# A change to a kernel

A Trainium2 kernel in Tile for eight cores. Each change is traced through the code before it is run; then its result is given, and at the end why.

## The inputs

From the reference program:

~~~python
kernel_name = 'mk_flamingo_gated_d1_seqx_r4_2a0895'
~~~

The reference program's inputs, by name, type and shape, before any split over the cores:

~~~text
x: bfloat16 [4, 512, 256]
ctx_1024: bfloat16 [4, 64, 256]
g_xattn: bfloat16 [1]
g_ffn: bfloat16 [1]
L0_xattn_Wq: bfloat16 [256, 1024]
L0_xattn_Wk: bfloat16 [256, 1024]
L0_xattn_Wv: bfloat16 [256, 1024]
L0_xattn_Wo: bfloat16 [1024, 256]
L0_xattn_bo: bfloat16 [256]
L0_ffn_W1: bfloat16 [8, 256, 1024]
L0_ffn_b1: bfloat16 [8, 1024]
L0_ffn_W2: bfloat16 [8, 1024, 256]
L0_ffn_b2: bfloat16 [8, 256]
L0_ffn_gate_W: bfloat16 [256, 8]
L0_ffn_shared_W: bfloat16 [256, 256]
L0_ffn_shared_b: bfloat16 [256]
L0_ffn_gamma: bfloat16 [256]
L0_ffn_beta: bfloat16 [256]
~~~

## The kernel

This version passes the check below.

~~~python
from concourse import mybir
import concourse.bass as bass
from concourse.libnrt import PhysicalAddress, get_dma_mask_from_physical
from concourse.replica_groups import logical_to_physical_core_id
dt = mybir.dt
ALU = mybir.AluOpType
AF = mybir.ActivationFunctionType
AX = mybir.AxisListType
BF, FH, F32 = dt.bfloat16, dt.float16, dt.float32
SUM_LO, SUM_HI = 0.0625, 32768.0
C = 112
E, D, H = 8, 256, 1024
PAD = 12
FIRST = 3
MARK = 128
TC = 80
FROM = (0, C - TC)
LAST = (slice(0, 128), slice(128, 256))
LIMIT = C
CORES = ("core_a", "core_b", "hbm")
def input_shard_spec():
    return {"x": (None, CORES, None)}
def kernel(tc, ins, outs):
    nc = tc.nc
    with tc.tile_pool(name="sb", bufs=1) as sb, tc.psum_pool(name="ps", bufs=5) as ps, \
            tc.psum_pool(name="psa", bufs=1) as psa, tc.tile_pool(name="rot", bufs=2) as rot:
        body(tc, nc, ins, outs[0], sb, ps, psa, rot)
def body(tc, nc, ins, out, sb, ps, psa, rot):
    V, S, G, PE = nc.vector, nc.scalar, nc.gpsimd, nc.tensor
    def bank(dtype=F32):
        return ps.tile([128, 512 if dtype == F32 else 1024], dtype, name="bank")
    accs = psa.tile([128, 3 * 512], F32, name="accs")
    acc = [accs[:, 384 + 512 * t:640 + 512 * t] for t in range(2)]
    with tc.manual_schedule():
        x_sb = sb.tile([128, 2, D], BF, name="x_sb")
        ctx = sb.tile([128, 2, D], BF, name="ctx")
        wq = sb.tile([128, 2, 1024], BF, name="wq")
        wk = sb.tile([128, 2, 1024], BF, name="wk")
        wv = sb.tile([128, 2, 1024], BF, name="wv")
        wo = sb.tile([128, 8, D], BF, name="wo")
        gw = sb.tile([128, 2, E], BF, name="gw")
        b1r = sb.tile([66, 128], BF, name="b1r")
        b2z = sb.tile([128, D], BF, name="b2z")
        cT = sb.tile([128, 256], BF, name="cT")
        sw = sb.tile([128, 2, D], BF, name="sw")
        w1 = [sb.tile([128, 2, H], BF, name=f"w1_{e}") for e in range(E)]
        w2 = [sb.tile([128, 8, D], BF, name=f"w2_{e}") for e in range(E)]
        y7 = sb.tile([C + E, D], BF, name="y7")
        gam_b = sb.tile([128, D], BF, name="gam_b")
        bet_b = sb.tile([128, D], BF, name="bet_b")
        eps = sb.tile([128, 1], F32, name="eps")
        every = sb.tile([128, 2, 8, D], BF, name="every")
        junk = sb.tile([128, 4], F32, name="junk")
        V.memset(eps[:], 1e-5)
        S.activation(junk[:, 0:1], eps[:], AF.Sqrt)
        SP = nc.sync
        SP.dma_start(out=ctx[:], in_=ins["ctx_1024"].rearrange("(t b) s d -> (b s) t d", t=2))
        SP.dma_start(out=x_sb[:], in_=ins["x"].rearrange("(t b) s d -> (b s) t d", t=2))
        for lo, hi in ((0, 256), (256, 512), (512, 1024)):
            SP.dma_start(out=wk[:, :, lo:hi], in_=ins["L0_xattn_Wk"][:, lo:hi].rearrange("(k p) n -> p k n", p=128))
        SP.dma_start(out=wq[:], in_=ins["L0_xattn_Wq"].rearrange("(k p) n -> p k n", p=128))
        gb = sb.tile([128, 2 + D], BF, name="gb")
        for z in (gb, b2z):
            G.memset(z[:], 0.0)
        SP.dma_start(out=gb[0:1, 0:1], in_=ins["g_xattn"].rearrange("(o n) -> o n", o=1))
        SP.dma_start(out=gb[0:1, 1:2], in_=ins["g_ffn"].rearrange("(o n) -> o n", o=1))
        SP.dma_start(out=gb[0:1, 2:2 + D], in_=ins["L0_xattn_bo"].rearrange("(o n) -> o n", o=1))
        SP.dma_start(out=wv[:], in_=ins["L0_xattn_Wv"].rearrange("(k p) n -> p k n", p=128))
        SP.dma_start(out=gw[:], in_=ins["L0_ffn_gate_W"].rearrange("(k p) n -> p k n", p=128))
        SP.dma_start(out=wo[:], in_=ins["L0_xattn_Wo"].rearrange("(k p) n -> p k n", p=128))
        SP.dma_start(out=b1r[0:64, :], in_=ins["L0_ffn_b1"].rearrange("e (m p) -> (e m) p", p=128))
        SP.dma_start(out=b1r[64:66, :], in_=ins["L0_ffn_shared_b"].rearrange("(m p) -> m p", p=128))
        def load_w1(e):
            SP.dma_start(out=w1[e][:], in_=ins["L0_ffn_W1"][e].rearrange("(k p) n -> p k n", p=128))
        def load_w2(e):
            SP.dma_start(out=w2[e][:], in_=ins["L0_ffn_W2"][e].rearrange("(m p) n -> p m n", p=128))
        for e in range(5):
            load_w1(e)
            load_w2(e)
            if e == 1:
                SP.dma_start(out=sw[:], in_=ins["L0_ffn_shared_W"].rearrange("(k p) n -> p k n", p=128))
                SP.dma_start(out=b2z[0:E, :], in_=ins["L0_ffn_b2"][:, :])
                SP.dma_start(out=y7[C:C + E, :], in_=ins["L0_ffn_b2"][:, :])
        onesb = sb.tile([128, 512], BF, name="onesb")
        V.memset(onesb[:, 0:256], 1.0)
        V.memset(onesb[:, 256:512], 1.0)
        idf = sb.tile([128, 128], F32, name="idf")
        G.memset(idf[:], 0.0)
        G.affine_select(out=idf[:], in_=idf[:], compare_op=ALU.not_equal, fill=1.0, base=0,
                        pattern=[[-1, 128]], channel_multiplier=1)
        idb = sb.tile([128, 128], BF, name="idb")
        G.tensor_copy(idb[:], idf[:])
        idh = sb.tile([128, 128], FH, name="idh")
        G.tensor_copy(idh[:], idf[:])
        bones = sb.tile([128, 2], FH, name="bones")
        G.memset(bones[:], 0.0)
        G.memset(bones[0:64, 0:1], 1.0)
        G.memset(bones[64:128, 1:2], 1.0)
        mean_b = sb.tile([128, 128], BF, name="mean_b")
        G.memset(mean_b[:], 1.0 / 256.0)
        hid = sb.tile([128, 128], FH, name="hid")
        G.tensor_scalar(out=hid[:], in0=idf[:], scalar1=0.5, scalar2=None, op0=ALU.mult)
        tri = [sb.tile([128, 128], BF, name=f"tri{t}") for t in range(2)]
        for t in range(2):
            G.memset(tri[t][:], (1.0, -1.0)[t])
            G.affine_select(out=tri[t][:], in_=tri[t][:], compare_op=ALU.is_ge, fill=0.0, base=0, pattern=[[1, 128]], channel_multiplier=-1)
            G.affine_select(out=tri[t][:], in_=tri[t][:], compare_op=ALU.not_equal, fill=float(MARK + (0, C - 1)[t]), base=0,
                            pattern=[[1, 128]], channel_multiplier=-1)
        iota1 = sb.tile([128, C], FH, name="iota1")
        G.iota(iota1[:], pattern=[[1, C]], base=MARK, channel_multiplier=0, allow_small_or_imprecise_dtypes=True)
        iotap = sb.tile([128, 1], F32, name="iotap")
        G.iota(iotap[:], pattern=[[0, 1]], base=0, channel_multiplier=1, allow_small_or_imprecise_dtypes=True)
        iota8 = sb.tile([128, E], F32, name="iota8")
        G.iota(iota8[:], pattern=[[1, E]], base=0, channel_multiplier=0, allow_small_or_imprecise_dtypes=True)
        nhalf = sb.tile([128, 4], F32, name="nhalf")
        G.memset(nhalf[:], -0.5)
        for z in (every,):
            G.memset(z[:], 0.0)
        gwf = sb.tile([128, 2, E], F32, name="gwf")
        G.tensor_copy(gwf[:], gw[:])
        wb = bank()
        def warm(n, cols=512):
            for _ in range(n):
                PE.matmul(wb[:, 0:cols], lhsT=onesb[:, 0:128], rhs=onesb[:, 0:cols], start=True, stop=True)
        st1 = sb.tile([128, 2, 6], F32, name="st1")
        mv1 = sb.tile([128, 2, 2], F32, name="mv1")
        sd1 = sb.tile([128, 2], F32, name="sd1")
        rs1 = sb.tile([128, 2], F32, name="rs1")
        xn = sb.tile([128, 2, D], FH, name="xn")
        ctxT = sb.tile([128, 2, 256], BF, name="ctxT")
        xnT = sb.tile([128, 2, 256], FH, name="xnT")
        warm(4, 256)
        warm(2)
        for k in range(2):
            pbc = bank(BF)
            for c in range(2):
                PE.transpose(pbc[:, c * 128:(c + 1) * 128], ctx[:, c, k * 128:(k + 1) * 128], idb[:])
            S.copy(ctxT[:, k, :], pbc[:, 0:256])
        for t in range(2):
            V.bn_stats(out=st1[:, t, :], in_=x_sb[:, t, :])
        for t in range(2):
            V.bn_aggr(out=mv1[:, t, :], in_=st1[:, t, :])
        S.activation(sd1[:], mv1[:, :, 1], AF.Sqrt, bias=eps[:])
        S.activation(junk[:, 1:2], sd1[:, 0:1], AF.Exp, scale=0.0)
        V.reciprocal(rs1[:], sd1[:])
        warm(1, 256)
        pbx = bank(FH)
        for t in range(2):
            V.tensor_scalar(out=xn[:, t, :], in0=x_sb[:, t, :], scalar1=mv1[:, t, 0:1], scalar2=rs1[:, t:t + 1],
                            op0=ALU.subtract, op1=ALU.mult)
        kT = [sb.tile([128, 2, 256], FH, name=f"kT{m}") for m in range(4)]
        qT = [sb.tile([128, 2, 256], FH, name=f"qT{m}") for m in range(4)]
        def proj(w, srcT, dst, scale, lo, hi, between=None):
            for i in range(lo, hi):
                p = bank()
                for mm in range(2):
                    m = 2 * i + mm
                    for k in range(2):
                        PE.matmul(p[:, mm * 256:(mm + 1) * 256], lhsT=w[:, k, m * 128:(m + 1) * 128], rhs=srcT[:, k, :],
                                  start=(k == 0), stop=(k == 1))
                if between:
                    between()
                    between = None
                o = dst[i][:].rearrange("p m n -> p (m n)")
                if i % 2 == 0:
                    S.mul(o, p[:], scale) if scale else S.copy(o, p[:])
                elif scale:
                    V.tensor_scalar_mul(o, p[:], scale)
                else:
                    V.tensor_copy(o, p[:])
        tg = sb.tile([128, 2], F32, name="tg")
        gwc = sb.tile([128, 2, E], F32, name="gwc")
        b1c = sb.tile([128, 66], F32, name="b1c")
        bo_t = sb.tile([128, D], F32, name="bo_t")
        xb = sb.tile([128, 2, D], F32, name="xb")
        proj(wk, ctxT, kT, None, 0, 1)
        def query_T():
            for t in range(2):
                for k in range(2):
                    PE.transpose(pbx[:, k * 256 + t * 128:k * 256 + t * 128 + 128], xn[:, t, k * 128:(k + 1) * 128], idh[:])
            V.tensor_copy(xnT[:].rearrange("p k n -> p (k n)"), pbx[:, 0:512])
        proj(wk, ctxT, kT, None, 1, 2, between=query_T)
        proj(wk, ctxT, kT, None, 2, 4)
        proj(wq, xnT, qT, 0.125, 0, 4)
        def gates():
            pb = bank()
            PE.matmul(pb[:, 0:2 + D], lhsT=onesb[:, 0:128], rhs=gb[:], start=True, stop=True)
            S.activation(tg[:], pb[:, 0:2], AF.Tanh)
            S.activation(bo_t[:], pb[:, 2:2 + D], AF.Copy, scale=tg[:, 0:1])
            for t in range(2):
                G.tensor_tensor(out=xb[:, t, :], in0=x_sb[:, t, :], in1=bo_t[:], op=ALU.add)
        eT = [[sb.tile([128, 4, 128], FH, name=f"eT{t}{u}") for u in range(2)] for t in range(2)]
        vt = [sb.tile([128, 8, 64], FH, name=f"vt{b}") for b in range(4)]
        on = sb.tile([128, 2, 2, 4, 2, 64], FH, name="on")
        oT = sb.tile([128, 2, 2, 4, 128], FH, name="oT")
        rc = sb.tile([128, 2, 2, 4, 2], F32, name="rc")
        x1 = sb.tile([128, 2, D], F32, name="x1")
        def scores(t):
            sg = [bank() for u in range(2)]
            for m in range(4):
                for jj in range(2):
                    for b2 in range(2):
                        b = 2 * t + b2
                        for u in range(2):
                            PE.matmul(sg[u][jj * 64:(jj + 1) * 64, m * 128 + b2 * 64:m * 128 + b2 * 64 + 64],
                                      lhsT=kT[m][u * 64:(u + 1) * 64, jj, b * 64:(b + 1) * 64],
                                      rhs=qT[m][u * 64:(u + 1) * 64, jj, b * 64:(b + 1) * 64], start=True, stop=True)
            for u in range(2):
                S.activation(eT[t][u][:].rearrange("p m n -> p (m n)"), sg[u][:], AF.Exp)
        def values(b, eng):
            pv = bank()
            for jj in range(2):
                for k in range(2):
                    PE.matmul(pv[jj * 64:(jj + 1) * 64, :].rearrange("p (m c) -> p m c", m=4),
                              lhsT=ctxT[:, k, b * 64:(b + 1) * 64],
                              rhs=wv[:, k, :].rearrange("p (m jj c) -> p m jj c", m=4, jj=2)[:, :, jj],
                              start=(k == 0), stop=(k == 1))
            o = vt[b][:].rearrange("p a d -> p (a d)")
            S.copy(o, pv[:]) if eng is S else V.tensor_copy(o, pv[:])
        def sums(t):
            psum = bank()
            pr = psum[:, 0:16].rearrange("p (jj m u) -> p jj m u", jj=2, m=4)
            for u in range(2):
                for m in range(4):
                    PE.matmul(pr[:, :, m, u], lhsT=eT[t][u][:, m, :], rhs=bones[:], start=True, stop=True)
            return psum
        def inverse(t, psum):
            V.reciprocal(rc[:, t].rearrange("p j m u -> p (j m u)"), psum[:, 0:16])
        def attend(t, normalised=False):
            po = [bank() for jj in range(2)]
            for jj in range(2):
                for u in range(2):
                    for m in range(4):
                        for b2 in range(2):
                            PE.matmul(po[jj][b2 * 64:(b2 + 1) * 64, (2 * m + u) * 64:(2 * m + u + 1) * 64],
                                      lhsT=eT[t][u][jj * 64:(jj + 1) * 64, m, b2 * 64:(b2 + 1) * 64],
                                      rhs=vt[2 * t + b2][jj * 64:(jj + 1) * 64, 2 * m + u, :], start=True, stop=True)
                if normalised:
                    V.tensor_copy(on[:, t, jj].rearrange("p m u d -> p (m u d)"), po[jj][:])
            return po
        def normalise(t, jj, po):
            V.tensor_tensor(out=on[:, t, jj].rearrange("p m u d -> p (m u) d"), in0=po[:].rearrange("p (a d) -> p a d", d=64),
                            in1=rc[:, t, jj].rearrange("p m u -> p (m u)").unsqueeze(2).broadcast_to([128, 8, 64]), op=ALU.mult)
        def flip(t, jj, eng):
            pt = bank(FH)
            for m in range(4):
                PE.transpose(pt[:, m * 128:(m + 1) * 128], on[:, t, jj, m].rearrange("p u d -> p (u d)"), idh[:])
            of = oT[:, t, jj].rearrange("p c n -> p (c n)")
            S.copy(of, pt[:, 0:512]) if eng is S else V.tensor_copy(of, pt[:, 0:512])
        pa = [None, None]
        def project(t, jj, out=True):
            if jj == 0:
                pa[t] = bank()
            for m in range(4):
                PE.matmul(pa[t][:, 0:D], lhsT=oT[:, t, jj, m, :], rhs=wo[:, 2 * m + jj, :],
                          start=(jj == 0 and m == 0), stop=(jj == 1 and m == 3))
            if jj == 1 and out:
                residual1(t)
        def residual1(t):
            V.scalar_tensor_tensor(out=x1[:, t, :], in0=pa[t][:, 0:D], scalar=tg[:, 0:1], in1=xb[:, t, :],
                                   op0=ALU.mult, op1=ALU.add)
        gates()
        values(0, V)
        values(1, V)
        scores(0)
        scores(1)
        values(2, V)
        values(3, S)
        sm0 = sums(0)
        inverse(0, sm0)
        pof = sb.tile([128, 512], F32, name="pof")
        po0 = attend(0)
        normalise(0, 0, po0[0])
        S.copy(pof[:], po0[1][:])
        pg = bank()
        for k in range(2):
            PE.matmul(pg[:, 0:E], lhsT=mean_b[:], rhs=gw[:, k, :], start=(k == 0), stop=(k == 1))
        sm1 = sums(1)
        inverse(1, sm1)
        po1 = attend(1)
        G.tensor_tensor(out=on[:, 0, 1].rearrange("p m u d -> p (m u) d"), in0=pof[:].rearrange("p (a d) -> p a d", d=64),
                        in1=rc[:, 0, 1].rearrange("p m u -> p (m u)").unsqueeze(2).broadcast_to([128, 8, 64]), op=ALU.mult)
        for jj in range(2):
            normalise(1, jj, po1[jj])
        flip(0, 0, S)
        warm(1)
        flip(1, 0, S)
        for k in range(2):
            V.tensor_tensor(out=gwc[:, k, :], in0=gwf[:, k, :], in1=pg[:, 0:E], op=ALU.subtract)
        flip(0, 1, V)
        project(0, 0)
        flip(1, 1, S)
        project(0, 1)
        pah = [bank() for c in range(2)]
        for c in range(2):
            for jj in range(2):
                for m in range(4):
                    PE.matmul(pah[c][:, 0:128], lhsT=oT[:, 1, jj, m, :], rhs=wo[:, 2 * m + jj, c * 128:(c + 1) * 128],
                              start=(jj == 0 and m == 0), stop=(jj == 1 and m == 3))
        S.activation(junk[:, 2:3], tg[:, 0:1], AF.Gelu, scale=0.0)
        x1T = sb.tile([128, 2, 2, 128], F32, name="x1T")
        v8 = sb.tile([128, 2, 8], F32, name="v8")
        i8 = sb.tile([128, 2, 8], dt.uint32, name="i8")
        m12 = sb.tile([128, 2, 2, E], BF, name="m12")
        mask = sb.tile([128, 2, E], BF, name="mask")
        posm = sb.tile([128, 2, E], F32, name="posm")
        st2 = sb.tile([128, 2, 6], F32, name="st2")
        mv2 = sb.tile([128, 2, 2], F32, name="mv2")
        ve2 = sb.tile([128, 2], F32, name="ve2")
        rs2 = sb.tile([128, 2], F32, name="rs2")
        nb2 = sb.tile([128, 2], F32, name="nb2")
        xl = sb.tile([128, 2, D], BF, name="xl")
        P = sb.tile([128, 2, E, TC], BF, name="P")
        xg = sb.tile([128, 2, E, C], BF, name="xg")
        pp = [None, None]
        def ln2(t):
            V.bn_stats(out=st2[:, t, :], in_=x1[:, t, :])
            ln2_rest(t)
            ln2_bias(t)
        def ln2_rest(t):
            V.bn_aggr(out=mv2[:, t, :], in_=st2[:, t, :])
            ln2_rstd(t)
        def ln2_rstd(t):
            V.tensor_scalar(out=ve2[:, t:t + 1], in0=mv2[:, t, 1:2], scalar1=1e-5, scalar2=None, op0=ALU.add)
            G.tensor_tensor(out=rs2[:, t:t + 1], in0=ve2[:, t:t + 1], in1=nhalf[:, 0:1], op=ALU.pow)
        def ln2_bias(t):
            V.tensor_scalar(out=nb2[:, t:t + 1], in0=mv2[:, t, 0:1], scalar1=rs2[:, t:t + 1], scalar2=-1.0, op0=ALU.mult, op1=ALU.mult)
        def xT(t, eng=V):
            pb = bank()
            for k in range(2):
                PE.transpose(pb[:, k * 128:(k + 1) * 128], x1[:, t, k * 128:(k + 1) * 128], idf[:])
            o = x1T[:, t].rearrange("p k n -> p (k n)")
            S.copy(o, pb[:, 0:256]) if eng is S else V.tensor_copy(o, pb[:, 0:256])
        def logits(t, pl=None, ks=(0, 1)):
            pl = pl or bank()
            for k in ks:
                PE.matmul(pl[:, 0:E], lhsT=x1T[:, t, k, :], rhs=gwc[:, k, :], start=(k == 0), stop=(k == 1))
            return pl
        def top2(t, pl):
            V.max(out=v8[:, t, :], in_=pl[:, 0:E])
            V.tensor_scalar(out=mask[:, t, :], in0=pl[:, 0:E], scalar1=v8[:, t, 1:2], scalar2=None, op0=ALU.is_ge)
        def top2_exact(t, pl):
            V.max(out=v8[:, t, :], in_=pl[:, 0:E])
            V.max_index(out=i8[:, t, :], in_max=v8[:, t, :], in_values=pl[:, 0:E])
        def chosen():
            V.tensor_tensor(out=m12[:], in0=iota8[:].unsqueeze(1).unsqueeze(1).broadcast_to([128, 2, 2, E]),
                            in1=i8[:, :, 0:2].unsqueeze(3).broadcast_to([128, 2, 2, E]), op=ALU.is_equal)
        def positions(t):
            pp[t] = bank()
            PE.matmul(pp[t][:, 0:E], lhsT=tri[t][:], rhs=mask[:, t], start=True, stop=True)
        def positions_out(t):
            V.tensor_copy(posm[:, t, :], pp[t][:, 0:E])
        def onehot(t, lo, hi, early=False):
            for e in range(lo, hi):
                V.tensor_scalar(out=P[:, t, e, :], in0=iota1[:, FROM[t]:FROM[t] + TC], scalar1=(pp[t][:, e:e + 1] if early else posm[:, t, e:e + 1]), scalar2=None, op0=ALU.is_equal)
        def gather_mm(pgx, k, t, lo, hi):
            for a, b in ((0, TC),) if t == 0 else ((C - TC, TC), (TC, C)):
                PE.matmul(pgx[:, 0:(hi - lo) * C].rearrange("p (e s) -> p e s", s=C)[:, :, a:b],
                          lhsT=xl[:, t, k * 128:(k + 1) * 128], rhs=P[:, t, lo:hi, a - FROM[t]:b - FROM[t]],
                          start=(t == 0), stop=(b == C))
        def gather(lo, hi, engs, banks=None):
            n = (hi - lo) * C
            for k in range(2):
                pgx = banks[k] if banks else bank()
                for t in range(2):
                    if t or not banks:
                        gather_mm(pgx, k, t, lo, hi)
                o = xg[:, k, lo:hi, :].rearrange("p e s -> p (e s)")
                S.copy(o, pgx[:, 0:n]) if engs[k] is S else V.tensor_copy(o, pgx[:, 0:n])
        xlT = sb.tile([128, 2, 256], BF, name="xlT")
        shT = sb.tile([128, 2, 256], FH, name="shT")
        def shared_T(t, eng):
            pb = bank(BF)
            for k in range(2):
                PE.transpose(pb[:, k * 128:(k + 1) * 128], xl[:, t, k * 128:(k + 1) * 128], idb[:])
            o, i = xlT[:, :, t * 128:(t + 1) * 128], pb[:, 0:256].rearrange("p (k n) -> p k n", k=2)
            S.copy(o, i) if eng is S else V.tensor_copy(o, i)
        def shared_mm(p, t, cs=(0, 1)):
            for c in cs:
                for k in range(2):
                    PE.matmul(p[:, c * 256 + t * 128:c * 256 + t * 128 + 128], lhsT=sw[:, k, c * 128:(c + 1) * 128],
                              rhs=xlT[:, k, t * 128:(t + 1) * 128], start=(k == 0), stop=(k == 1))
        def shared_gelu(p):
            for c in range(2):
                S.activation(shT[:, c, :], p[:, c * 256:(c + 1) * 256], AF.Gelu, bias=b1c[:, 64 + c:65 + c])
        def residual1_half(c):
            cols = slice(c * 128, (c + 1) * 128)
            V.scalar_tensor_tensor(out=x1[:, 1, cols], in0=pah[c][:, 0:128], scalar=tg[:, 0:1], in1=xb[:, 1, cols],
                                   op0=ALU.mult, op1=ALU.add)
        V.bn_stats(out=st2[:, 0, :], in_=x1[:, 0, :])
        residual1_half(0)
        V.bn_aggr(out=mv2[:, 0, :], in_=st2[:, 0, :])
        residual1_half(1)
        ln2_rstd(0)
        def x1_T(t, k):
            pb = bank()
            PE.transpose(pb[:, 0:128], x1[:, t, k * 128:(k + 1) * 128], idf[:])
            S.copy(x1T[:, t, k, :], pb[:, 0:128])
        def normalised2(t):
            S.activation(xl[:, t, :], x1[:, t, :], AF.Identity, bias=nb2[:, t:t + 1], scale=rs2[:, t:t + 1])
        x1_T(0, 0)
        x1_T(0, 1)
        V.bn_stats(out=st2[:, 1, :], in_=x1[:, 1, :])
        x1_T(1, 0)
        x1_T(1, 1)
        ln2_rest(1)
        ln2_bias(0)
        normalised2(0)
        pl0 = logits(0)
        top2(0, pl0)
        pl1 = logits(1)
        positions(0)
        V.max(out=v8[:, 1, :], in_=pl1[:, 0:E])
        ln2_bias(1)
        normalised2(1)
        V.tensor_scalar(out=mask[:, 1, :], in0=pl1[:, 0:E], scalar1=v8[:, 1, 1:2], scalar2=None, op0=ALU.is_ge)
        onehot(0, 0, 1, early=True)
        warm(1)
        shared_T(0, V)
        pbb = bank(BF)
        PE.transpose(pbb[:, 0:66], b1r[:], idb[0:66, 0:66])
        S.copy(b1c[:], pbb[:, 0:66])
        positions(1)
        onehot(1, 0, 1, early=True)
        g0 = [bank() for k in range(2)]
        for k in range(2):
            gather_mm(g0[k], k, 0, 0, 1)
        psh = bank()
        shared_mm(psh, 0, (0,))
        for t in range(2):
            positions_out(t)
        dl = sb.tile([128, 2], F32, name="dl")
        th = sb.tile([128, 2], F32, name="th")
        wt = sb.tile([128, 2, 2], F32, name="wt")
        comb = sb.tile([128, 2, E], F32, name="comb")
        def top_weights(full=False):
            G.tensor_tensor(out=dl[:], in0=v8[:, :, 0], in1=v8[:, :, 1], op=ALU.subtract)
            G.tensor_tensor(out=dl[:], in0=dl[:], in1=rs2[:], op=ALU.mult)
            S.activation(th[:], dl[:], AF.Tanh, scale=0.5)
            G.tensor_scalar(out=wt[:, :, 1], in0=th[:], scalar1=-0.5, scalar2=0.5, op0=ALU.mult, op1=ALU.add)
            if full:
                G.tensor_scalar(out=wt[:, :, 0], in0=th[:], scalar1=0.5, scalar2=0.5, op0=ALU.mult, op1=ALU.add)
        def combine():
            for t, pl in ((0, pl0), (1, pl1)):
                V.tensor_scalar(out=comb[:, t, :], in0=pl[:, 0:E], scalar1=v8[:, t, 0:1], scalar2=th[:, t:t + 1],
                                op0=ALU.is_ge, op1=ALU.mult)
            for t in range(2):
                V.scalar_tensor_tensor(out=comb[:, t, :], in0=mask[:, t, :], scalar=wt[:, t, 1:2], in1=comb[:, t, :],
                                       op0=ALU.mult, op1=ALU.add)
        def combine_exact():
            for t in range(2):
                V.tensor_scalar(out=comb[:, t, :], in0=m12[:, t, 0, :], scalar1=wt[:, t, 0:1], scalar2=None, op0=ALU.mult)
            for t in range(2):
                V.scalar_tensor_tensor(out=comb[:, t, :], in0=m12[:, t, 1, :], scalar=wt[:, t, 1:2], in1=comb[:, t, :],
                                       op0=ALU.mult, op1=ALU.add)
        top_weights()
        onehot(0, 1, 2)
        onehot(1, 1, 2)
        gather(0, 1, (S, V), g0)
        shared_mm(psh, 0, (1,))
        shared_T(1, V)
        gather(1, 2, (V, V))
        pc16 = sb.tile([128, 4 * E, 2, 2], BF, name="pc16")
        G.memset(pc16[:, E:], 0.0)
        pcT = sb.tile([4 * E, 128], BF, name="pcT")
        pcR = sb.tile([1, E, 2, 256], BF, name="pcR")
        pcB = sb.tile([C, E, 2, 256], BF, name="pcB")
        pcD = nc.dram_tensor("pos_com_rows", [E, 2, 256], BF)
        def rows_cast():
            V.tensor_scalar(out=pc16[:, 0:E, 0, :], in0=posm[:].rearrange("p t e -> p e t"), scalar1=float(-MARK), scalar2=None, op0=ALU.add)
            V.tensor_copy(pc16[:, 0:E, 1, :], comb[:].rearrange("p t e -> p e t"))
        def rows_out():
            p = bank(BF)
            PE.transpose(p[:, 0:128], pc16[:].rearrange("p e a t -> p (e a t)"), idb[:])
            V.tensor_copy(pcT[:], p[0:4 * E, 0:128])
            SP.dma_start(out=pcR[0:1].rearrange("o e a (t n) -> o (e a t) n", t=2), in_=pcT[:])
        def rows_in(lo, hi):
            G.partition_broadcast(pcB[:, lo:hi].rearrange("p e a n -> p (e a n)"), pcR[0:1, lo:hi].rearrange("p e a n -> p (e a n)"), channels=C)
        Sw = sb.tile([C + E, E, 256], BF, name="Sw")
        hT, ys = {}, {}
        def up(e, half=None):
            if half != 1:
                hT[e] = rot.tile([128, 8, C], BF, name="hT")
            for q in range(2) if half is None else (half,):
                ph = bank()
                for mm in range(4):
                    m = 4 * q + mm
                    for k in range(2):
                        PE.matmul(ph[:, mm * C:(mm + 1) * C], lhsT=w1[e][:, k, m * 128:(m + 1) * 128], rhs=xg[:, k, e, :],
                                  start=(k == 0), stop=(k == 1))
                for mm in range(4):
                    m = 4 * q + mm
                    S.activation(hT[e][:, m, :], ph[:, mm * C:(mm + 1) * C], AF.Gelu, bias=b1c[:, e * 8 + m:e * 8 + m + 1])
        def shared_add(dst, t, last=False):
            for c in range(2):
                PE.matmul(dst[:, c * 128:(c + 1) * 128], lhsT=shT[:, c, t * 128:(t + 1) * 128], rhs=hid[:], start=False, stop=(last and c == 1))
        def down(e):
            py = bank()
            if e < E - 1:
                for m in range(8):
                    PE.matmul(py[0:C, 0:D], lhsT=hT[e][:, m, :], rhs=w2[e][:, m, :], start=(m == 0), stop=(m == 7))
                ys[e] = sb.tile([C, D], BF, name=f"y{e}_")
                V.tensor_copy(ys[e][:], py[0:C, 0:D])
                return
            ys[e] = y7
            for c, cols in enumerate(LAST):
                n = cols.stop - cols.start
                if c:
                    py = bank()
                for m in range(8):
                    PE.matmul(py[0:C, 0:n], lhsT=hT[e][:, m, :], rhs=w2[e][:, m, cols], start=(m == 0), stop=(m == 7))
                V.tensor_copy(y7[0:C, cols], py[0:C, 0:n])
        def slots(e):
            V.scalar_tensor_tensor(out=Sw[0:C, e, :], in0=pcB[:, e, 0, :], scalar=iotap[0:C, :], in1=pcB[:, e, 1, :],
                                   op0=ALU.is_equal, op1=ALU.mult)
        def scatter(e):
            for t in range(2):
                for c, cols in enumerate(LAST):
                    PE.matmul(acc[t][:, cols], lhsT=Sw[0:C, e, t * 128:(t + 1) * 128], rhs=ys[e][:, cols],
                              start=(e == 0 and (t, c) != (1, 0)), stop=False)
                if e == 4:
                    shared_add(acc[t], t)
        def scatter_last(c):
            cols = LAST[c]
            for t in range(2):
                PE.matmul(acc[t][:, cols], lhsT=Sw[:, E - 1, t * 128:(t + 1) * 128], rhs=y7[:, cols], start=False, stop=((t, c) != (1, 0)))
        def fallback():
            for t in range(2):
                for u in range(2):
                    ps_ = bank()
                    for m in range(4):
                        for jj in range(2):
                            for b2 in range(2):
                                b = 2 * t + b2
                                PE.matmul(ps_[b2 * 64:(b2 + 1) * 64, (2 * m + jj) * 64:(2 * m + jj + 1) * 64],
                                          lhsT=qT[m][u * 64:(u + 1) * 64, jj, b * 64:(b + 1) * 64],
                                          rhs=kT[m][u * 64:(u + 1) * 64, jj, b * 64:(b + 1) * 64], start=True, stop=True)
                    s3 = ps_[:].rearrange("p (j n) -> p j n", j=8)
                    mx = rot.tile([128, 8], F32, name="mx")
                    V.tensor_reduce(out=mx[:], in_=s3, axis=AX.X, op=ALU.max)
                    ex = rot.tile([128, 8, 64], F32, name="ex")
                    V.tensor_tensor(out=ex[:], in0=s3, in1=mx[:].unsqueeze(2).broadcast_to([128, 8, 64]), op=ALU.subtract)
                    S.activation(ex[:], ex[:], AF.Exp)
                    V.tensor_reduce(out=mx[:], in_=ex[:], axis=AX.X, op=ALU.add)
                    V.reciprocal(mx[:], mx[:])
                    en = rot.tile([128, 8, 64], FH, name="en")
                    V.tensor_tensor(out=en[:], in0=ex[:], in1=mx[:].unsqueeze(2).broadcast_to([128, 8, 64]), op=ALU.mult)
                    pt = bank(FH)
                    for m in range(4):
                        PE.transpose(pt[:, m * 128:(m + 1) * 128], en[:, 2 * m:2 * m + 2, :].rearrange("p a n -> p (a n)"), idh[:])
                    S.copy(eT[t][u][:].rearrange("p m n -> p (m n)"), pt[:, 0:512])
                attend(t, normalised=True)
                for jj in range(2):
                    flip(t, jj, S)
                    project(t, jj)
                ln2(t)
                xT(t)
                S.activation(xl[:, t, :], x1[:, t, :], AF.Identity, bias=nb2[:, t:t + 1], scale=rs2[:, t:t + 1])
                top2_exact(t, logits(t))
            chosen()
            top_weights(full=True)
            combine_exact()
            for t in range(2):
                shared_T(t, V)
            psh = bank()
            for t in range(2):
                shared_mm(psh, t)
            shared_gelu(psh)
            V.memset(cT[:], 0.0)
            pc = bank()
            for t in range(2):
                PE.transpose(pc[0:E, t * 128:(t + 1) * 128], comb[:, t, :], idf[:])
            V.tensor_copy(cT[0:E, :], pc[0:E, 0:256])
            full = sb.tile([128, 2, D], F32, name="full")
            for t in range(2):
                pd = bank()
                PE.matmul(pd[:, 0:D], lhsT=cT[:, t * 128:(t + 1) * 128], rhs=b2z[:], start=True, stop=False)
                shared_add(pd, t, True)
                V.tensor_copy(full[:, t, :], pd[:, 0:D])
            for e in range(E):
                hf = rot.tile([128, 8, 256], BF, name="hf")
                for m in range(8):
                    ph = bank()
                    for k in range(2):
                        PE.matmul(ph[:, 0:256], lhsT=w1[e][:, k, m * 128:(m + 1) * 128], rhs=xlT[:, k, :], start=(k == 0), stop=(k == 1))
                    S.activation(hf[:, m, :], ph[:, 0:256], AF.Gelu, bias=b1c[:, e * 8 + m:e * 8 + m + 1])
                for t in range(2):
                    py = bank()
                    for m in range(8):
                        PE.matmul(py[:, 0:D], lhsT=hf[:, m, t * 128:(t + 1) * 128], rhs=w2[e][:, m, :], start=(m == 0), stop=(m == 7))
                    V.scalar_tensor_tensor(out=full[:, t, :], in0=py[:, 0:D], scalar=comb[:, t, e:e + 1], in1=full[:, t, :],
                                           op0=ALU.mult, op1=ALU.add)
            for t in range(2):
                V.tensor_copy(acc[t][:, 0:D], full[:, t, :])
            residual()
            S.activation(junk[:, 3:4], eps[:], AF.Sqrt)
            for i in range(PAD):
                V.memset(junk[:, 3:4], 0.0)
        num = sb.tile([128, 2 * E], F32, name="num")
        bad = sb.tile([128, 58], BF, name="bad")
        rcc = sb.tile([128, 32], F32, name="rcc")
        flag = sb.tile([1, 1], dt.int32, name="flag")
        flagf = sb.tile([1, 1], F32, name="flagf")
        rcf = rc[:].rearrange("p t j m u -> p (t j m u)")
        cnt = sb.tile([128, 2], F32, name="cnt")
        def check_bad():
            V.tensor_scalar(out=rcc[:], in0=rcf, scalar1=1.0 / SUM_LO, scalar2=1.0 / SUM_HI, op0=ALU.min, op1=ALU.max)
            V.tensor_reduce(out=cnt[:], in_=mask[:], axis=AX.X, op=ALU.add)
            V.tensor_tensor(out=bad[:, 0:32], in0=rcc[:], in1=rcf, op=ALU.not_equal)
            pn = bank()
            PE.matmul(pn[:, 0:2 * E], lhsT=onesb[:, 0:128], rhs=mask[:].rearrange("p t e -> p (t e)"), start=True, stop=True)
            V.tensor_copy(num[:], pn[:, 0:2 * E])
            V.tensor_scalar(out=bad[:, 32:48], in0=num[:], scalar1=float(TC), scalar2=None, op0=ALU.is_gt)
            V.tensor_tensor(out=num[:, 0:E], in0=num[:, 0:E], in1=num[:, E:], op=ALU.add)
            V.tensor_scalar(out=bad[:, 50:58], in0=num[:, 0:E], scalar1=float(LIMIT), scalar2=None, op0=ALU.is_gt)
            V.tensor_scalar(out=bad[:, 48:50], in0=cnt[:], scalar1=2.0, scalar2=None, op0=ALU.not_equal)
        def check_flag():
            pf = bank()
            PE.matmul(pf[:, 0:58], lhsT=onesb[:, 0:128], rhs=bad[:], start=True, stop=True)
            V.tensor_reduce(out=flagf[:], in_=pf[0:1, 0:58], axis=AX.X, op=ALU.add)
            V.tensor_copy(flag[:], flagf[:])
        xr = sb.tile([128, 2, D], F32, name="xr")
        gam_t = sb.tile([128, D], F32, name="gam_t")
        def residual():
            for t in range(2):
                V.scalar_tensor_tensor(out=xr[:, t, :], in0=bet_b[:], scalar=tg[:, 1:2], in1=x1[:, t, :], op0=ALU.mult, op1=ALU.add)
        up(0)
        for t in range(2):
            onehot(t, 2, 4)
        combine()
        rows_cast()
        shared_mm(psh, 1)
        up(1)
        gather(2, 4, (V, V))
        rows_out()
        SP.dma_start(out=pcD[:, :, :].rearrange("e a (t n) -> (e a t) n", t=2), in_=pcT[:])
        for e in range(5, E):
            load_w1(e)
            load_w2(e)
            if e == 5:
                for t, key in ((gam_b, "L0_ffn_gamma"), (bet_b, "L0_ffn_beta")):
                    SP.dma_start(out=t[:], in_=ins[key].rearrange("(o n) -> o n", o=1).broadcast_to([128, D]))
                SP.dma_start(out=Sw[C:C + E, E - 1, :], in_=pcD[:, 1, :])
        rows_in(0, FIRST)
        rows_in(FIRST, E)
        for t in range(2):
            onehot(t, 4, 6)
        down(0)
        for t in range(2):
            onehot(t, 6, 8)
        up(2)
        gather(4, 6, (V, V))
        down(1)
        shared_gelu(psh)
        gather(6, 8, (V, V))
        up(3)
        slots(0)
        slots(1)
        down(2)
        scatter(0)
        up(4)
        scatter(1)
        slots(2)
        down(3)
        scatter(2)
        slots(3)
        slots(4)
        for e in range(4, E):
            if e + 1 < E:
                up(e + 1)
            if e == E - 1:
                rv = nc.values_load(flag[0:1, 0:1], min_val=0, max_val=128 * 58)
            down(e)
            scatter(e - 1)
            if e == 4:
                check_bad()
                slots(5)
                residual()
            elif e == 5:
                check_flag()
                slots(6)
                slots(7)
                S.activation(gam_t[:], gam_b[:], AF.Copy, scale=tg[:, 1:2])
        S.activation(junk[:, 3:4], hT[E - 1][:, 7, 0:1], AF.Sqrt, bias=eps[:], scale=0.0)
        scatter_last(0)
        scatter_last(1)
        with tc.If(rv > 0):
            fallback()
        st3 = sb.tile([128, 2, 3, 6], F32, name="st3")
        mv3 = sb.tile([128, 2, 2], F32, name="mv3")
        sd3 = sb.tile([128, 3], F32, name="sd3")
        rs3 = sb.tile([128, 2], F32, name="rs3")
        o = sb.tile([128, 2, D], F32, name="o")
        res = sb.tile([128, 2, D], BF, name="res")
        def rstd3(t):
            S.activation(sd3[:, t:t + 1], mv3[:, t, 1:2], AF.Sqrt, bias=eps[:])
        def scaled3(t):
            V.scalar_tensor_tensor(out=o[:, t, :], in0=acc[t][:, 0:D], scalar=mv3[:, t, 0:1], in1=gam_t[:], op0=ALU.subtract, op1=ALU.mult)
            V.reciprocal(rs3[:, t:t + 1], sd3[:, t:t + 1])
        def result3(t):
            V.scalar_tensor_tensor(out=res[:, t, :], in0=o[:, t, :], scalar=rs3[:, t:t + 1], in1=xr[:, t, :], op0=ALU.mult, op1=ALU.add)
        def stats1(c):
            V.bn_stats(out=st3[:, 1, c, :], in_=acc[1][:, (0, 64, 160)[c]:(64, 160, 256)[c]])
        for c in range(2):
            V.bn_stats(out=st3[:, 0, c, :], in_=acc[0][:, LAST[c]])
        stats1(0)
        V.bn_aggr(out=mv3[:, 0, :], in_=st3[:, 0, 0:2])
        rstd3(0)
        stats1(1)
        scaled3(0)
        stats1(2)
        result3(0)
        V.bn_aggr(out=mv3[:, 1, :], in_=st3[:, 1])
        rstd3(1)
        scaled3(1)
        result3(1)
    ov = out[:, :, :].rearrange("(t b) (r s) d -> t b s r d", t=2, r=8)
    with tc.collective(replica_groups=[list(range(8))], shared_outs=[every[:]], sems=4) as cc:
        for arm in tc.SwitchCoreId([mybir.EngineType.Pool], n=128):
            r = arm.logical % 8
            dst = logical_to_physical_core_id(arm.logical - r, 0)
            pa = PhysicalAddress.from_phys(dst)
            if r == 0:
                cc.wait_entry_barrier(synchronizes=[every[:]])
            total = 0
            for q in range(1, 8):
                src = logical_to_physical_core_id(arm.logical - r + q, 0)
                mask = get_dma_mask_from_physical(src, dst)
                total += mask.bit_count()
            for t in range(2):
                for b2 in range(2):
                    rows = slice(b2 * 64, (b2 + 1) * 64)
                    sem = cc.sems[2 * t + b2]
                    if r:
                        mask = get_dma_mask_from_physical(arm.pa.phys, dst)
                        cc.remote_dma(every[rows, t, r, :], res[rows, t, :], remote_sem=sem, pid=pa.pnc, routing_id=pa.rid,
                                      dma_engine_mask=mask)
                    else:
                        cc.wait_inc(sem, total, acquire=[every[rows, t]])
    with tc.manual_schedule():
        nc.sync.dma_start(out=ov[0][:, :, 0], in_=res[:, 0, :])
        for t in range(2):
            for b2 in range(2):
                eng = nc.sync if b2 == 0 else nc.scalar
                eng.dma_start(out=ov[t, b2][:, 1:8], in_=every[b2 * 64:(b2 + 1) * 64, t, 1:8, :])
        nc.scalar.dma_start(out=ov[1][:, :, 0], in_=res[:, 1, :])
~~~

## The check

Each version is built for the chip and then run in the instruction-level simulator with its race detector on. The run must end, and the outputs must be finite and agree with the reference within bounds. A version can fail by a data race, a semaphore race, a deadlock, NaN or inf, wrong values, a read of memory that it has not written, or a refusal by the build. The simulator fills memory that was never written with NaN and refuses most reads of bytes that still belong to an earlier tile. Tile gives a tile its slot at its first write; tiles of one tag take their slots in the order in which the code first writes them, while other ready work may be reordered; a deadlock over slots is found when the kernel is built.

## Change 1, to the kernel above

~~~diff
--- before.py
+++ after.py
@@ -1,3 +1,4 @@
+from contextlib import ExitStack
 from concourse import mybir
 import concourse.bass as bass
 from concourse.libnrt import PhysicalAddress, get_dma_mask_from_physical
@@ -22,15 +23,13 @@
     return {"x": (None, CORES, None)}
 def kernel(tc, ins, outs):
     nc = tc.nc
-    with tc.tile_pool(name="sb", bufs=1) as sb, tc.psum_pool(name="ps", bufs=5) as ps, \
-            tc.psum_pool(name="psa", bufs=1) as psa, tc.tile_pool(name="rot", bufs=2) as rot:
-        body(tc, nc, ins, outs[0], sb, ps, psa, rot)
-def body(tc, nc, ins, out, sb, ps, psa, rot):
+    with tc.tile_pool(name="sb", bufs=1) as sb, tc.tile_pool(name="rot", bufs=2) as rot, ExitStack() as psum:
+        body(tc, nc, ins, outs[0], sb, psum, rot)
+def body(tc, nc, ins, out, sb, psum, rot):
     V, S, G, PE = nc.vector, nc.scalar, nc.gpsimd, nc.tensor
+    banks = [psum.enter_context(tc.psum_pool(name="ps8", bufs=8))]
     def bank(dtype=F32):
-        return ps.tile([128, 512 if dtype == F32 else 1024], dtype, name="bank")
-    accs = psa.tile([128, 3 * 512], F32, name="accs")
-    acc = [accs[:, 384 + 512 * t:640 + 512 * t] for t in range(2)]
+        return banks[0].tile([128, 512 if dtype == F32 else 1024], dtype, name="bank")
     with tc.manual_schedule():
         x_sb = sb.tile([128, 2, D], BF, name="x_sb")
         ctx = sb.tile([128, 2, D], BF, name="ctx")
@@ -657,6 +656,10 @@
         slots(0)
         slots(1)
         down(2)
+        psum.pop_all().close()
+        accs = psum.enter_context(tc.psum_pool(name="accs", bufs=1, reuse_waits="tile")).tile([128, 3 * 512], F32, name="accs")
+        acc = [accs[:, 384 + 512 * t:640 + 512 * t] for t in range(2)]
+        banks[0] = psum.enter_context(tc.psum_pool(name="ps5", bufs=5, reuse_waits="tile"))
         scatter(0)
         up(4)
         scatter(1)
~~~

### Trace

1. The hunks in order.
 - Hunk 1 imports `ExitStack`.
 - Hunk 2 drops the pools `ps` (5 buffers) and `psa` (1 buffer of three banks). It opens `sb`, `rot` and a stack `psum`, and passes `psum` to `body`.
 - Hunk 3 opens pool `ps8` with 8 buffers. `bank()` now takes from `banks[0]`, and the early lines making `accs` and `acc` go.
 - Hunk 4, after `down(2)`, closes `ps8` and opens pool `accs` (one [128, 1536] F32 tile) and `ps5` (5 buffers), both with `reuse_waits="tile"`. It makes `acc` and replaces `banks[0]`.
 - No SBUF shape, semaphore count or arithmetic line changes.

2. Space. A `bank()` tile is 512 x 4 = 2048 bytes or 1024 x 2 = 2048 bytes, exactly one bank. `ps8` takes 8 x 2048 = 16384 bytes, the whole partition of PSUM as the Trainium skill gives it. After the switch, `accs` takes 1536 x 4 = 6144 bytes (three banks) and `ps5` takes 5 x 2048 = 10240, again 16384. If both generations were live at once, 32768 bytes would be needed. `psum.pop_all().close()` moves the exit callback of `ps8` to a new stack and runs it before either new pool is entered, so they are not open together. `psum` is left empty and usable, and the outer `with` closes the two new pools.

3. Names. Does a removed name remain in use? `ps` and `psa` occur only in the removed lines; `ps_` in `fallback` is separate. `sums` makes a local `psum = bank()` and `inverse` has a parameter `psum`; neither rebinds the stack in `body`. `gather(..., banks=None)` hides the list only inside `gather`, and the `bank()` it calls looks up `banks` in `body`. `acc` is now bound late. Its readers are `scatter`, `scatter_last`, `fallback`, `scaled3`, `stats1`, the loop of `V.bn_stats` and the call `shared_add(acc[t], t)`; the first to run is `scatter(0)`, immediately after the new lines.

4. Is any tile of `ps8` touched after the close?
 - `wb` ends with the `warm(1)` before `shared_T(0, V)`.
 - `pbx` ends in `query_T`; `pa` ends in `residual1`; `pah` ends in `residual1_half`.
 - `pp[t]` is last read by `positions_out` and the early one-hots; later one-hots read `posm`.
 - `pl0` and `pl1` end in `combine()`, called after `up(0)`.
 - `psh` ends in `shared_gelu(psh)`, before `up(3)`.
 - `g0` ends in `gather(0, 1, ...)`.
 - `up(3)` and `down(2)` make local banks whose last readers are the GELU activations and `V.tensor_copy(ys[e][:], ...)`, all traced before the close.
 - `fallback` makes its own `psh`, and its `project` calls rebind `pa[t]` before reading.
 No old handle crosses the switch.

5. The more serious question: may PE write `accs` while Scalar or Vector still reads the old banks? At the switch, the latest tiles are two `ph` of `up(3)`, read by four Gelu activations each, and `py` of `down(2)`, read by one Vector copy. Any of them may lie in the three banks of `accs`. The Trainium skill's PSUM page says two engines on one bank and quadrant raise a collision, reads included, so a wait is essential. The first write is `PE.matmul(acc[t][:, cols], ...)` in `scatter(0)`. Releases depend on every accessor of a tile, and a later tile over that space waits for them; `reuse_waits="tile"` on both new pools asks for that reuse wait at tile granularity. Those accessors are already in program order before `scatter(0)`. Nothing printed removes the dependency, and the argument is given on both new pools rather than one.

6. Can that first wait be too narrow? `accs` is one tile over three banks, and its first matmul touches only columns 384:512 of bank 0. The next writes column 512 on, bank 1, and the last 1024:1152, bank 2. A slot is given to a tile whole at its first write, so release of old tiles under all three banks falls on that slot, not on the 128 columns. Later matmuls follow on PE, which the skill says starts and completes matmuls in program order.

7. Written bits, since these banks now hold stale data and bits. For e = 0: (0,0) starts in bank 0; (0,1) starts at 512:640 in bank 1; (1,0) writes 896:1024 in bank 1 with start False; (1,1) starts at 1024:1152 in bank 2. By the skill, a start clears the bits of the whole 2 KiB bank in the written quadrants, here all four. Hence (0,1) clears stale bits under 896:1024, and (1,0) overwrites. For e = 1 all starts are False and every column adds. At e = 4 `shared_add` adds; `scatter_last` adds with the 120-row operand. Nothing else issues a start in those banks, as `ps5` owns the other five. The final reads cover only acc columns 0:256, all written.

8. Deadlock. Does any old tile need work queued behind `scatter(0)` on PE to be released? All its accessors precede the switch in every queue, and their inputs do too: `hT[3]` is written by activations needing `xg` from `gather(2, 4, ...)`, earlier. The wait points backward only. Before the switch there are 8 slots instead of 5, so fewer waits. The peak of held tiles around the gather is `pl0`, `pl1`, `pp` pairs, `g0` and `psh`, partly released, which fitted five. After the switch, five slots serve `up` (one at a time, in order), `down`, the checks and `fallback`, with no long-lived tile; `psh` no longer holds one.

9. Scope. `ps8` is opened before `tc.manual_schedule()` and closed inside it; the new pools open inside and close outside. The printed lines show no rule on this, and the Trainium skill does not say. PSUM has only one pool open at the close, so a stack order within PSUM is kept; `sb` and `rot` were opened earlier and remain open.

10. Weighing. Space, bits, late binding and old handles close by count. The riskiest new access is the first matmul of `scatter(0)` into banks that `up(3)` and `down(2)` may still be draining; the release of those tiles, with `reuse_waits="tile"`, closes it. The remaining risk is a refusal or incomplete wait in the pool reopening. The forecast is a pass.

Verdict before the run: it passes the check (chance of passing: 80 in 100).

### Result

The version passed the check.

## Why change 1 passed

A near version deadlocked:

~~~text
concourse.bass_interp.DeadlockException: Deadlock detected!
Tile bank_652 (needed by I-653, InstMatmult from kernel.py::387) is waiting for a slot of tag 'bank' (without tag= or offset=, a tile's tag is its name) of pool 'ps3' (bufs=3); all of that tag's slots are held by bank_622, bank_648, bank_649.
If the tiles on a line above must be live at the same time, raise bufs= for their tag or give some of them another tag.
Core 0, ins I-654, InstMatmult from kernel.py::387 deadlocked waiting for instruction I-653, InstMatmult from kernel.py::387 to start in instruction I-654
[cut]
~~~

From that version to this one:

~~~diff
--- before.py
+++ after.py
@@ -24,18 +24,11 @@
 def kernel(tc, ins, outs):
     nc = tc.nc
-    with tc.tile_pool(name="sb", bufs=1) as sb, tc.psum_pool(name="ps", bufs=5) as ps, \
-            tc.tile_pool(name="rot", bufs=2) as rot, ExitStack() as late:
-        body(tc, nc, ins, outs[0], sb, ps, late, rot)
-def body(tc, nc, ins, out, sb, ps, late, rot):
+    with tc.tile_pool(name="sb", bufs=1) as sb, tc.tile_pool(name="rot", bufs=2) as rot, ExitStack() as psum:
+        body(tc, nc, ins, outs[0], sb, psum, rot)
+def body(tc, nc, ins, out, sb, psum, rot):
     V, S, G, PE = nc.vector, nc.scalar, nc.gpsimd, nc.tensor
-    early = ExitStack()
-    ps3 = early.enter_context(tc.psum_pool(name="ps3", bufs=3))
-    turn = [0]
+    banks = [psum.enter_context(tc.psum_pool(name="ps8", bufs=8))]
     def bank(dtype=F32):
-        p = ps
-        if turn[0] is not None:
-            p = ps if turn[0] < 5 else ps3
-            turn[0] = (turn[0] + 1) % 8
-        return p.tile([128, 512 if dtype == F32 else 1024], dtype, name="bank")
+        return banks[0].tile([128, 512 if dtype == F32 else 1024], dtype, name="bank")
     with tc.manual_schedule():
         x_sb = sb.tile([128, 2, D], BF, name="x_sb")
@@ -664,8 +657,8 @@
         slots(1)
         down(2)
-        turn[0] = None
-        early.close()
-        accs = late.enter_context(tc.psum_pool(name="psa", bufs=1)).tile([128, 3 * 512], F32, name="accs")
+        psum.pop_all().close()
+        accs = psum.enter_context(tc.psum_pool(name="accs", bufs=1, reuse_waits="tile")).tile([128, 3 * 512], F32, name="accs")
         acc = [accs[:, 384 + 512 * t:640 + 512 * t] for t in range(2)]
+        banks[0] = psum.enter_context(tc.psum_pool(name="ps5", bufs=5, reuse_waits="tile"))
         scatter(0)
         up(4)
~~~

The easiest place to break was the slot count at `psh = bank()`, while `pl0`, `pl1` and both `g0` banks are live. `pl0` and `pl1` are held until `combine()`, which the code places behind the Vector copy of `g0[1]`. The `g0` banks are held until `gather(0, 1, (S, V), g0)` finishes them with matmuls that the code places behind `shared_mm(psh, 0, (0,))` on PE. With `psh` that makes five long-lived tiles. `positions_out` frees `pp[0]` and `pp[1]` without needing `psh`. One pool with `bufs=8` covers all of this, because any free bank serves any call.

The near version also had eight banks, but `p = ps if turn[0] < 5 else ps3` tied every call to a pool. Counting the `bank()` calls from `wb` as 0, `pl0` is 39, `g0` is 45 and 46, and `psh` is 47. Modulo 8 these give 7, 5, 6 and 7, all in `ps3`. The message fits: `bank_652`, `psh`, waits while `bank_622`, `bank_648` and `bank_649`, `pl0` and the two `g0` banks, hold its three slots. The names are matched by counting, since the message prints only numbers.

The deciding rule, from the message, is that a tile waits for a slot of its own pool and tag. Free banks in `ps` did not help.

At the switch, the run shows no race between the reopened pools and their old readers in the simulator; chip not run.

The trace in hindsight. The forecast was right. Step 8 decided it: it found eight slots where five had sufficed and named `pl0`, `pl1`, the `pp` pairs, `g0` and `psh` as the peak. It did not separate the five that must stay from the `pp` pairs, which `positions_out` frees. Step 1 numbers four hunks where the diff prints three: its hunks 2 and 3 are one. Steps 5 and 6 rested on a guess at what `reuse_waits="tile"` does, and step 9 on the builder accepting pools closed and opened inside `tc.manual_schedule()`. The pass settles that the build accepts both and that the detector found no race at the reuse; it does not show whether the argument itself was needed.

To carry over. When PSUM banks are split between pools by a fixed turn, count the tiles live together in each pool, not in total, and check whether their releases sit behind the waiting matmul on PE.
